# Reworked first-tile prologue, mask-based hi/lo split of the low-rank factors, a single mask-flatten DMA, and mask transpose moved ahead of the last second-layer block

A Trainium2 kernel in raw Bass, reviewed for correctness before it was run.

## The reference

~~~python
import numpy as np
import jax
import jax.numpy as jnp
def _softmax(x, axis=-1):
    return jax.nn.softmax(x, axis=axis)
def _gelu(x):
    return jax.nn.gelu(x, approximate=True)
def _silu(x):
    return jax.nn.silu(x)
def _sigmoid(x):
    return jax.nn.sigmoid(x)
def _layernorm(x, axis=-1, eps=1e-05):
    m = jnp.mean(x, axis=axis, keepdims=True)
    v = jnp.var(x, axis=axis, keepdims=True)
    return (x - m) / jnp.sqrt(v + eps)
def _scatter_add(tgt, idx, src, axis=0):
    return tgt.at[idx].add(src)
def _segment_sum(src, seg, n):
    return jax.ops.segment_sum(src, seg, n)
kernel_name = 'mk_adaln_ffn_d1_seqx_r2_b56b73'
def setup_inputs(seed: int=0):
    np.random.seed(seed)
    _w = jnp.asarray
    def _rec_inputs():
        import jax
        import jax.numpy as jnp
        _rk = jax.random.key(seed)
        x = -0.0003929 + 0.9999 * jax.random.normal(jax.random.fold_in(_rk, 1), (16, 512, 512), jnp.float32)
        _lenS = 512 - jax.random.randint(jax.random.fold_in(_rk, 7), (16,), 0, max(1, 512 // 4) + 1, jnp.int32)
        _lenS2 = 512 - jax.random.randint(jax.random.fold_in(_rk, 8), (16,), 0, max(1, 512 // 4) + 1, jnp.int32)
        fside_Bx1x1024x16_0 = 0.00222621 + 0.99962 * jax.random.normal(jax.random.fold_in(_rk, 11), (16, 1, 512, 16), jnp.float32)
        cond_1024 = -0.00745576 + 0.997402 * jax.random.normal(jax.random.fold_in(_rk, 12), (16, 512), jnp.float32)
        return (x, fside_Bx1x1024x16_0, cond_1024)
    x, fside_Bx1x1024x16_0, cond_1024 = _rec_inputs()
    def _L0_cond_setup():
        import jax, jax.numpy as jnp
        import numpy as np
        B, F_, IN, OUT, R = (32, 256, 512, 512, 16)
        key = jax.random.key(seed)
        ks = jax.random.split(key, 6)
        x = jax.random.normal(ks[0], (B, F_, IN), dtype=jnp.float32)
        u = jax.random.normal(ks[1], (B, 1, OUT, R), dtype=jnp.float32)
        v = jax.random.normal(ks[2], (B, 1, IN, R), dtype=jnp.float32)
        b = jax.random.normal(ks[3], (B, 1, OUT), dtype=jnp.float32)
        lim = 1.0 / np.sqrt(IN)
        W = jax.random.uniform(ks[4], (OUT, IN), minval=-lim, maxval=lim, dtype=jnp.float32)
        fc_bias = jax.random.uniform(ks[5], (OUT,), minval=-lim, maxval=lim, dtype=jnp.float32)
        return {'x': x, 'u': u, 'v': v, 'b': b, 'W': W, 'fc_bias': fc_bias}
    _L0_cond_all = _L0_cond_setup()
    _L0_cond_in = {k: v for k, v in _L0_cond_all.items() if k in ('W', 'fc_bias')}
    del _L0_cond_all
    def _L0_ffn_setup():
        import jax, jax.numpy as jnp
        import numpy as np
        N_BLOCKS = 16
        BLOCK = 128
        TOP_K = N_BLOCKS // 4
        key = jax.random.key(seed)
        ks = jax.random.split(key, 7)
        D, H = (512, 2048)
        s = lambda k, shape, scale: jax.random.normal(k, shape, dtype=jnp.float32) * scale
        return {'x': s(ks[0], (4, 2048, D), 1.0), 'w_router': s(ks[1], (D, N_BLOCKS), 0.03), 'b_router': s(ks[2], (N_BLOCKS,), 0.01), 'w1': s(ks[3], (H, D), 0.03), 'b1': s(ks[4], (H,), 0.01), 'w2': s(ks[5], (D, H), 0.03), 'b2': s(ks[6], (D,), 0.01)}
    _L0_ffn_all = _L0_ffn_setup()
    _L0_ffn_in = {k: v for k, v in _L0_ffn_all.items() if k in ('w_router', 'b_router', 'w1', 'b1', 'w2', 'b2')}
    del _L0_ffn_all
    return {'x': x, 'fside_Bx1x1024x16_0': fside_Bx1x1024x16_0, 'cond_1024': cond_1024, 'L0_cond_W': _L0_cond_in['W'], 'L0_cond_fc_bias': _L0_cond_in['fc_bias'], 'L0_ffn_w_router': _L0_ffn_in['w_router'], 'L0_ffn_b_router': _L0_ffn_in['b_router'], 'L0_ffn_w1': _L0_ffn_in['w1'], 'L0_ffn_b1': _L0_ffn_in['b1'], 'L0_ffn_w2': _L0_ffn_in['w2'], 'L0_ffn_b2': _L0_ffn_in['b2']}
def reference(x, fside_Bx1x1024x16_0, cond_1024, L0_cond_W, L0_cond_fc_bias, L0_ffn_w_router, L0_ffn_b_router, L0_ffn_w1, L0_ffn_b1, L0_ffn_w2, L0_ffn_b2):
    import jax
    import jax.numpy as jnp
    def _L0_cond_ref(x, u, v, b, W, fc_bias):
        import jax, jax.numpy as jnp
        import numpy as np
        B, F_, IN, OUT, R = (32, 256, 512, 512, 16)
        inch = x.shape[-1]
        r = v.shape[-1]
        z1 = jnp.einsum('bfi,bir->bfr', x, v[:, 0]) / inch
        z = jnp.einsum('bfr,bor->bfo', z1, u[:, 0]) / r
        y = jnp.einsum('bfi,oi->bfo', x, W) + fc_bias + z + b
        return jax.nn.gelu(y, approximate=False)
    def _L0_ffn_ref(x, w_router, b_router, w1, b1, w2, b2):
        import jax, jax.numpy as jnp
        import numpy as np
        N_BLOCKS = 16
        BLOCK = 128
        TOP_K = N_BLOCKS // 4
        orig_shape = x.shape
        D = orig_shape[-1]
        xf = x.reshape(-1, D)
        prob = jax.nn.softmax(xf @ w_router + b_router, axis=-1)
        _, idx = jax.lax.top_k(prob, TOP_K)
        mask = (idx[:, :, None] == jnp.arange(N_BLOCKS)[None, None, :]).any(axis=1)
        mask = mask.astype(x.dtype)
        w1b = w1.reshape(N_BLOCKS, BLOCK, D)
        b1b = b1.reshape(N_BLOCKS, BLOCK)
        w2b = jnp.transpose(w2.reshape(D, N_BLOCKS, BLOCK), (1, 2, 0))
        h = jax.nn.relu(jnp.einsum('nd,ebd->neb', xf, w1b) + b1b[None])
        y = jnp.einsum('neb,ebd,ne->nd', h, w2b, mask)
        y = y + b2[None, :]
        return y.reshape(orig_shape)
    x = x + _L0_ffn_ref(_L0_cond_ref(x, fside_Bx1x1024x16_0, fside_Bx1x1024x16_0, cond_1024[:, None, :], L0_cond_W, L0_cond_fc_bias), L0_ffn_w_router, L0_ffn_b_router, L0_ffn_w1, L0_ffn_b1, L0_ffn_w2, L0_ffn_b2)
    return x
_drawn_inputs = setup_inputs
def setup_inputs(seed=0):
    import zlib
    import numpy as np
    out = dict(_drawn_inputs(seed))
    spreads = {}
    factors = {'L0_ffn_b1': 8.0, 'L0_ffn_b2': 5.677}
    for name, (base, spread) in spreads.items():
        noise = np.random.default_rng([zlib.crc32(name.encode()), seed]).standard_normal(out[name].shape)
        drawn = base * np.exp(spread * noise) if base else spread * noise
        out[name] = jnp.asarray(drawn.astype(out[name].dtype))
    for name, factor in factors.items():
        out[name] = (out[name] * factor).astype(out[name].dtype)
    return out
~~~

## The kernel before

This version passed the check below.

~~~python
from contextlib import ExitStack
import concourse.bass as bass
from concourse import mybir
P = 128
NT = 16
D = 512
NE = 16
KC = D // P
NTOK = 512
TOPK = 4
NSTAGE = 4
NBANK = 4
NHB = 3
ALU = mybir.AluOpType
ACT = mybir.ActivationFunctionType
AX = mybir.AxisListType
F32 = mybir.dt.float32
F32R = mybir.dt.float32r
BF16 = mybir.dt.bfloat16
LOWRANK_SCALE = 1.0 / (512 * 16)
KEEP = 3.3895313892515355e38
HI, LO = 0, 1
def tensor_order():
    out = [("we", 0, k) for k in range(KC)] + [("W", 0, c) for c in range(KC)]
    out += [("r", 0), ("lt", 0), ("f1", 0, 0), ("mt", 0), ("f1", 0, 1)]
    for t in range(NT):
        more = t + 1 < NT
        for e in range(12):
            out.append(("f1", t, e + 2))
            if more and 3 <= e + 2 <= 6:
                out.append(("we", t + 1, e - 1))
            out.append(("f2", t, e))
        if more:
            out += [("f1", t, 14), ("f1", t, 15)]
            out += [("W", t + 1, c) for c in range(KC)]
            out += [("f2", t, 12), ("r", t + 1), ("f2", t, 13), ("lt", t + 1), ("f2", t, 14),
                    ("f1", t + 1, 0), ("f2", t, 15), ("mt", t + 1), ("f1", t + 1, 1)]
        else:
            out += [("f1", t, 14), ("f2", t, 12), ("f1", t, 15), ("f2", t, 13), ("f2", t, 14), ("f2", t, 15)]
    return out
def side_order(order):
    out = [("F", 0)]
    for g in order:
        kind, t = g[0], g[1]
        if kind == "f2":
            if g[2] == 15:
                out.append(("y", t))
            continue
        if kind == "f1":
            e = g[2]
            if e == 0:
                continue
            if t == 0 and e + 1 < NE:
                out.append(("ws", e + 1))
            out.append(g)
            if t + 1 < NT:
                if e == 2:
                    out.append(("F", t + 1))
                if 7 <= e <= 10:
                    out.append(("x", t + 1, e - 7))
            if e != 15 or t + 1 == NT:
                out.append(("relu", t, e))
            continue
        if kind == "W" and t == 0 and g[2] == 0:
            out += [("x", 0, k) for k in range(KC)] + [("ws", 0)]
        out.append(g)
        if kind == "W" and g[2] == KC - 1 and t > 0:
            out.append(("relu", t - 1, 15))
        if kind == "r" and t == 0:
            out.append(("ws", 1))
        if kind == "mt":
            out += [("f1", t, 0), ("relu", t, 0)]
    return out
def stage_order(side):
    out = []
    for g in side:
        if g[0] == "F":
            out.append(g)
        elif g[0] == "we":
            out.append(g)
        elif g[0] == "x":
            out.append(g)
        elif g[0] == "ws":
            out += [("ws", g[1], 0), ("ws", g[1], 1)]
        elif g[0] == "y":
            out += [("y", g[1], c) for c in range(KC)]
    return out
def adaln_ffn(nc, xT, fT, condT, wT, fcT, wrT, br, w1T, b1T, w2T, b2T, outT):
    order = tensor_order()
    side = side_order(order)
    stage = stage_order(side)
    slot_of = {g: n for n, g in enumerate(stage)}
    banked = [g for g in order if g[0] != "f2"]
    bank_of = {g: n for n, g in enumerate(banked)}
    with ExitStack() as ctx:
        def sb(name, shape, dt):
            return ctx.enter_context(nc.sbuf_tensor(name, shape, dt))
        def sem(name):
            return ctx.enter_context(nc.semaphore(name))
        w1s = sb("w1s", [P, NE, 2, D], F32R)
        w2s = sb("w2s", [P, NE, 2, D], F32R)
        wls = sb("wls", [P, KC, 2, D], F32R)
        xs = sb("xs", [P, KC, 2, NTOK], F32R)
        gs = sb("gs", [P, KC, 2, NTOK], F32R)
        hs = sb("hs", [P, NHB, 2, NTOK], F32R)
        fa = sb("fa", [P, D], F32R)
        fb = sb("fb", [P, D], F32R)
        wrs = sb("wrs", [P, KC, 2 * NE], F32R)
        stg = sb("stg", [P, NSTAGE, D], F32)
        tv = sb("tv", [P, 2, NTOK], F32)
        tg = sb("tg", [P, 2, NTOK], F32)
        lgT = sb("lgT", [2 * NE, NTOK], F32)
        mrow = sb("mrow", [NE, NTOK], BF16)
        mflat = sb("mflat", [P, 4, NTOK], BF16)
        mbc = sb("mbc", [P, 2, NTOK], BF16)
        idb = sb("idb", [P, P], BF16)
        fold = sb("fold", [2 * NE, NE], F32)
        fcb = sb("fcb", [P, KC], F32)
        cnd = sb("cnd", [P, NT, KC], F32)
        gbias = sb("gbias", [P, NT, KC], F32)
        b1c = sb("b1c", [P, NE], F32)
        b2c = sb("b2c", [P, KC], F32)
        brc = sb("brc", [2 * NE, 1], F32)
        wrf = sb("wrf", [P, KC, NE], F32)
        lmax = sb("lmax", [P, 4], F32)
        lsub = sb("lsub", [P, 4, NE], F32)
        lexp = sb("lexp", [P, 4, NE], F32)
        lsum = sb("lsum", [P, 4], F32)
        lrec = sb("lrec", [P, 4], F32)
        prob = sb("prob", [P, 4, NE + 4], F32)
        top = sb("top", [P, 4, 8], F32)
        rep = sb("rep", [P, 4, NE + 4], F32)
        keep = sb("keep", [P, 4, NE], BF16)
        yb = [ctx.enter_context(nc.psum_tensor(f"yb{c}", [P, NTOK], F32)) for c in range(KC)]
        wb = [ctx.enter_context(nc.psum_tensor(f"wb{c}", [P, NTOK], F32)) for c in range(NBANK)]
        s_ld = [sem(f"s_ld{n}") for n in range(NSTAGE)]
        s_st = [sem(f"s_st{n}") for n in range(NSTAGE)]
        s_cld = sem("s_cld")
        s_z = sem("s_z")
        s_bz = sem("s_bz")
        s_cst = sem("s_cst")
        s_gb = sem("s_gb")
        s_wrh = sem("s_wrh")
        s_wrl = sem("s_wrl")
        p_we, p_W, p_r, p_lt, p_mt = (sem(n) for n in ("p_we", "p_W", "p_r", "p_lt", "p_mt"))
        p_f1, p_f2, p_y = (sem(n) for n in ("p_f1", "p_f2", "p_y"))
        a_fa, a_fb, a_wh, a_xh, a_sh = (sem(n) for n in ("a_fa", "a_fb", "a_wh", "a_xh", "a_sh"))
        a_gel, a_relu, a_exp, a_mrow = (sem(n) for n in ("a_gel", "a_relu", "a_exp", "a_mrow"))
        v_fl, v_wa, v_wl, v_xl, v_sl = (sem(n) for n in ("v_fl", "v_wa", "v_wl", "v_xl", "v_sl"))
        v_gh, v_gl, v_t, v_l, v_lg = (sem(n) for n in ("v_gh", "v_gl", "v_t", "v_l", "v_lg"))
        v_mx, v_sub, v_k, v_keep, v_y = (sem(n) for n in ("v_mx", "v_sub", "v_k", "v_keep", "v_y"))
        g_bc = sem("g_bc")
        d_mask = sem("d_mask")
        def f2_done(t, e):
            if e == 15:
                return p_y, 4 * (t + 1)
            return p_f2, 15 * t + e + 1
        def bank_read(g):
            kind, t = g[0], g[1]
            if kind == "we":
                return v_wa, 4 * t + g[2] + 1
            if kind == "W":
                return a_gel, 4 * t + g[2] + 1
            if kind == "r":
                return v_lg, t + 1
            if kind == "lt":
                return v_sub, t + 1
            if kind == "mt":
                return a_mrow, t + 1
            return v_t, 16 * t + g[2] + 1
        def stage_read(n):
            g = stage[n]
            kind, t = g[0], g[1]
            if kind == "F":
                return v_fl, 3 * (t + 1)
            if kind == "we":
                return v_wl, 4 * t + g[2] + 1
            if kind == "x":
                return v_xl, 4 * t + g[2] + 1
            if kind == "ws":
                return v_sl, 2 * t + g[2] + 1
            return s_st[n % NSTAGE], 16 * len([m for m in range(n % NSTAGE, n + 1, NSTAGE) if stage[m][0] == "y"])
        def bank(g):
            return wb[bank_of[g] % NBANK]
        def piece(g):
            return stg[:, slot_of[g] % NSTAGE, :]
        def piece_in(g):
            n = slot_of[g]
            return s_ld[n % NSTAGE], 16 * (n // NSTAGE + 1)
        def waiter(eng):
            seen = {}
            def wait(pair):
                s, v = pair
                if v > 0 and seen.get(s.name, 0) < v:
                    seen[s.name] = v
                    eng.wait_ge(s, v)
            return wait
        block = ctx.enter_context(nc.Block())
        @block.sync
        def _(sp):
            wait = waiter(sp)
            def source(g):
                kind = g[0]
                if kind == "F":
                    return fT[g[1]]
                if kind == "we":
                    return wT[g[2]]
                if kind == "ws":
                    return (w1T, w2T)[g[2]][g[1]]
                return xT[g[1], g[2]]
            def load(n):
                if n >= NSTAGE:
                    wait(stage_read(n - NSTAGE))
                sp.dma_start(stg[:, n % NSTAGE, :], source(stage[n])).then_inc(s_ld[n % NSTAGE], 16)
            def store(n):
                _, t, c = stage[n]
                wait((v_y, 4 * t + c + 1))
                sp.dma_start(outT[t, c], stg[:, n % NSTAGE, :]).then_inc(s_st[n % NSTAGE], 16)
            for n in range(len(stage)):
                if n >= NSTAGE and stage[n - NSTAGE][0] == "y":
                    store(n - NSTAGE)
                load(n)
            for n in range(len(stage) - NSTAGE, len(stage)):
                store(n)
            for n in range(NSTAGE):
                mine = len([m for m in range(n, len(stage), NSTAGE) if stage[m][0] == "y"])
                sp.wait_ge(s_st[n], 16 * mine)
        @block.gpsimd
        def _(pool):
            wait = waiter(pool)
            pool.memset(idb[:, :], 0.0).then_inc(s_z, 1)
            pool.memset(fold[:, :], 0.0).then_inc(s_z, 1)
            wait((s_z, 2))
            pool.affine_select(out=idb[:, :], in_=idb[:, :], compare_op=ALU.not_equal, fill=1.0,
                               base=0, pattern=[[-1, P]], channel_multiplier=1).then_inc(s_cst, 1)
            pool.affine_select(out=fold[:, :], in_=fold[:, :], compare_op=ALU.not_equal, fill=1.0,
                               base=0, pattern=[[-1, NE]], channel_multiplier=1).then_inc(s_z, 1)
            wait((s_z, 3))
            pool.affine_select(out=fold[:, :], in_=fold[:, :], compare_op=ALU.not_equal, fill=1.0,
                               base=-NE, pattern=[[-1, NE]], channel_multiplier=1).then_inc(s_cst, 1)
            for i in range(NT * NE):
                t, e = divmod(i, NE)
                wait((d_mask, 64 * (t + 1)))
                if i >= 2:
                    wait((v_t, i - 1))
                q = 32 * (e // 4)
                pool.partition_broadcast(mbc[:, i % 2, :], mflat[q:q + 1, e % 4, :]).then_inc(g_bc, 1)
        @block.scalar
        def _(act):
            wait = waiter(act)
            for dst, src in ((fcb[:, :], fcT), (cnd[:, :, :], condT), (b1c[:, :], b1T), (b2c[:, :], b2T),
                             (wrf[:, :, :], wrT)):
                act.dma_start(dst, src).then_inc(s_cld, 16)
            wait((s_bz, 1))
            act.dma_start(brc[0:NE, :], br).then_inc(s_cld, 16)
            wait((s_cld, 96))
            act.activation(wrs[:, :, 0:NE], wrf[:, :, :], ACT.Copy).then_inc(s_wrh, 1)
            for g in side:
                kind, t = g[0], g[1]
                if kind == "F":
                    wait(piece_in(g))
                    wait((p_we, 4 * t))
                    act.activation(fa[:, :], piece(g), ACT.Copy).then_inc(a_fa, 1)
                    act.activation(fb[0:64, :], piece(g)[0:64, :], ACT.Copy).then_inc(a_fb, 1)
                elif kind == "we":
                    wait((v_wa, 4 * t + g[2] + 1))
                    wait((p_W, 4 * t))
                    act.activation(wls[:, g[2], HI, :], piece(g), ACT.Copy).then_inc(a_wh, 1)
                elif kind == "x":
                    wait(piece_in(g))
                    wait((p_W, 4 * t))
                    act.activation(xs[:, g[2], HI, :], piece(g), ACT.Copy).then_inc(a_xh, 1)
                elif kind == "ws":
                    for j, w in enumerate((w1s, w2s)):
                        wait(piece_in(("ws", t, j)))
                        act.activation(w[:, t, HI, :], piece(("ws", t, j)), ACT.Copy).then_inc(a_sh, 1)
                elif kind == "W":
                    n = 4 * t + g[2]
                    wait((s_gb, 1))
                    wait((v_gl, n - 1))
                    wait((p_W, n + 1))
                    act.activation(tg[:, n % 2, :], bank(g)[:, :], ACT.Gelu,
                                   bias=gbias[:, t, g[2]:g[2] + 1]).then_inc(a_gel, 1)
                elif kind == "lt":
                    wait((v_sub, t + 1))
                    act.activation(lexp[:, :, :], lsub[:, :, :], ACT.Exp).then_inc(a_exp, 1)
                elif kind == "mt":
                    wait((p_mt, t + 1))
                    wait((d_mask, 64 * t))
                    act.activation(mrow[:, :], bank(g)[0:NE, :].bitcast(BF16)[:, 0:NTOK], ACT.Copy).then_inc(a_mrow, 1)
                    wait((g_bc, NE * t))
                    wait((a_mrow, t + 1))
                    for j in range(4):
                        act.dma_start(mflat[0:97:32, j, :], mrow[j:13 + j:4, :]).then_inc(d_mask, 16)
                elif kind == "relu":
                    i = NE * t + g[2]
                    wait((v_t, i + 1))
                    if i >= NHB:
                        wait(f2_done(*divmod(i - NHB, NE)))
                    act.activation(hs[:, i % NHB, HI, :], tv[:, i % 2, :], ACT.Relu).then_inc(a_relu, 1)
        @block.vector
        def _(dve):
            wait = waiter(dve)
            chain = [0]
            def step(ins):
                chain[0] += 1
                ins.then_inc(v_k, 1)
                wait((v_k, chain[0]))
            dve.memset(brc[:, :], 0.0).then_inc(s_bz, 1)
            step(dve.memset(prob[:, :, :], -1.0))
            wait((s_cld, 96))
            dve.tensor_tensor(gbias[:, :, :], cnd[:, :, :],
                              fcb[:, :].unsqueeze(1).broadcast_to([P, NT, KC]), ALU.add).then_inc(s_gb, 1)
            wait((s_wrh, 1))
            dve.tensor_tensor(wrs[:, :, NE:2 * NE], wrf[:, :, :], wrs[:, :, 0:NE].bitcast(F32),
                              ALU.subtract).then_inc(s_wrl, 1)
            for g in side:
                kind, t = g[0], g[1]
                if kind == "F":
                    src = piece(g)
                    wait(piece_in(g))
                    wait((a_fb, t + 1))
                    dve.tensor_tensor(fb[64:128, :], src[64:128, :], fa[64:128, :].bitcast(F32),
                                      ALU.subtract).then_inc(v_fl, 1)
                    dve.tensor_tensor(fa[32:64, :], src[32:64, :], fa[32:64, :].bitcast(F32),
                                      ALU.subtract).then_inc(v_fl, 1)
                    wait((v_fl, 3 * t + 1))
                    dve.tensor_tensor(fa[96:128, :], src[96:128, :], fa[96:128, :].bitcast(F32),
                                      ALU.subtract).then_inc(v_fl, 1)
                elif kind == "we":
                    n = 4 * t + g[2]
                    wait((p_we, n + 1))
                    wait(piece_in(g))
                    dve.scalar_tensor_tensor(piece(g), bank(g)[:, :], LOWRANK_SCALE, piece(g),
                                             ALU.mult, ALU.add).then_inc(v_wa, 1)
                    wait((a_wh, n + 1))
                    dve.tensor_tensor(wls[:, g[2], LO, :], piece(g), wls[:, g[2], HI, :].bitcast(F32),
                                      ALU.subtract).then_inc(v_wl, 1)
                elif kind == "x":
                    wait((a_xh, 4 * t + g[2] + 1))
                    dve.tensor_tensor(xs[:, g[2], LO, :], piece(g), xs[:, g[2], HI, :].bitcast(F32),
                                      ALU.subtract).then_inc(v_xl, 1)
                elif kind == "ws":
                    for j, w in enumerate((w1s, w2s)):
                        wait((a_sh, 2 * t + j + 1))
                        dve.tensor_tensor(w[:, t, LO, :], piece(("ws", t, j)), w[:, t, HI, :].bitcast(F32),
                                          ALU.subtract).then_inc(v_sl, 1)
                elif kind == "W":
                    n = 4 * t + g[2]
                    wait((a_gel, n + 1))
                    wait((p_f1, NE * t))
                    dve.tensor_copy(gs[:, g[2], HI, :], tg[:, n % 2, :]).then_inc(v_gh, 1)
                    wait((v_gh, n + 1))
                    dve.tensor_tensor(gs[:, g[2], LO, :], tg[:, n % 2, :], gs[:, g[2], HI, :].bitcast(F32),
                                      ALU.subtract).then_inc(v_gl, 1)
                elif kind == "r":
                    wait((p_r, t + 1))
                    dve.tensor_scalar(lgT[:, :], bank(g)[0:2 * NE, :], brc[:, 0:1], None, ALU.add).then_inc(v_lg, 1)
                elif kind == "lt":
                    lg = bank(g)[:, 0:4 * NE].rearrange("p (q e) -> p q e", q=4)
                    wait((p_lt, t + 1))
                    dve.tensor_reduce(lmax[:, :], lg, AX.X, ALU.max).then_inc(v_mx, 1)
                    wait((v_mx, t + 1))
                    dve.tensor_tensor(lsub[:, :, :], lg, lmax[:, :].unsqueeze(2).broadcast_to([P, 4, NE]),
                                      ALU.subtract).then_inc(v_sub, 1)
                    wait((a_exp, t + 1))
                    step(dve.tensor_reduce(lsum[:, :], lexp[:, :, :], AX.X, ALU.add))
                    step(dve.reciprocal(lrec[:, :], lsum[:, :]))
                    step(dve.tensor_tensor(prob[:, :, 0:NE], lexp[:, :, :],
                                           lrec[:, :].unsqueeze(2).broadcast_to([P, 4, NE]), ALU.mult))
                    for q in range(4):
                        last = dve.max(top[:, q, :], prob[:, q, 0:NE])
                        if q < 3:
                            chain[0] += 1
                            last.then_inc(v_k, 1)
                    step(last)
                    step(dve.memset(top[:, :, TOPK:8], -1.0))
                    for q in range(4):
                        last = dve.match_replace(rep[:, q, :], top[:, q, :], prob[:, q, :], -2.0)
                        if q < 3:
                            chain[0] += 1
                            last.then_inc(v_k, 1)
                    step(last)
                    dve.tensor_scalar(keep[:, :, :], rep[:, :, 0:NE], -1.5, KEEP,
                                      ALU.is_lt, ALU.mult).then_inc(v_keep, 1)
                elif kind == "f1":
                    i = NE * t + g[2]
                    wait((p_f1, i + 1))
                    wait((g_bc, i + 1))
                    wait((v_l, i - 1))
                    dve.scalar_tensor_tensor(tv[:, i % 2, :], bank(g)[:, :], b1c[:, g[2]:g[2] + 1],
                                             mbc[:, i % 2, :], ALU.add, ALU.min).then_inc(v_t, 1)
                elif kind == "relu":
                    i = NE * t + g[2]
                    wait((a_relu, i + 1))
                    dve.scalar_tensor_tensor(hs[:, i % NHB, LO, :], tv[:, i % 2, :], 0.0,
                                             hs[:, i % NHB, HI, :].bitcast(F32), ALU.max,
                                             ALU.subtract).then_inc(v_l, 1)
                elif kind == "y":
                    for c in range(KC):
                        src = piece(("y", t, c))
                        wait(piece_in(("y", t, c)))
                        wait((p_y, 4 * t + c + 1))
                        dve.scalar_tensor_tensor(src, yb[c][:, :], b2c[:, c:c + 1], src,
                                                 ALU.add, ALU.add).then_inc(v_y, 1)
        @block.tensor
        def _(pe):
            wait = waiter(pe)
            def split3(out, pairs):
                n = 3 * len(pairs)
                terms = [(w(HI), x(HI)) for w, x in pairs] + [(w(LO), x(HI)) for w, x in pairs]
                terms += [(w(HI), x(LO)) for w, x in pairs]
                for j, (w, x) in enumerate(terms):
                    last = pe.matmul(out, w, x, start=(j == 0), stop=(j == n - 1))
                return last
            for g in order:
                kind, t = g[0], g[1]
                if kind != "f2":
                    n = bank_of[g]
                    if n >= NBANK:
                        wait(bank_read(banked[n - NBANK]))
                    out = bank(g)
                if kind == "we":
                    k = g[2]
                    wait((v_fl, 3 * (t + 1)))
                    wait((a_fb, t + 1))
                    pe.matmul(out[:, :], fa[:, k * P:(k + 1) * P], fb[:, :], start=True, stop=True).then_inc(p_we, 1)
                elif kind == "W":
                    c = g[2]
                    wait((v_wl, 4 * (t + 1)))
                    wait((v_xl, 4 * (t + 1)))
                    split3(out[:, :], [
                        (lambda h, k=k: wls[:, k, h, c * P:(c + 1) * P], lambda h, k=k: xs[:, k, h, :])
                        for k in range(KC)]).then_inc(p_W, 1)
                elif kind == "r":
                    wait((s_wrl, 1))
                    for j in range(2 * KC):
                        h, k = divmod(j, KC)
                        wait((v_gl, 4 * t + k + 1))
                        last = pe.matmul(out[0:2 * NE, :], wrs[:, k, :], gs[:, k, h, :],
                                         start=(j == 0), stop=(j == 2 * KC - 1))
                    last.then_inc(p_r, 1)
                elif kind == "lt":
                    wait((s_cst, 2))
                    wait((v_lg, t + 1))
                    for q in range(4):
                        last = pe.matmul(out[:, q * NE:(q + 1) * NE], lgT[:, q * P:(q + 1) * P], fold[:, :],
                                         start=True, stop=True)
                    last.then_inc(p_lt, 1)
                elif kind == "mt":
                    wait((v_keep, t + 1))
                    for q in range(4):
                        last = pe.transpose(out[0:NE, :].bitcast(BF16)[:, q * P:(q + 1) * P], keep[:, q, :],
                                            idb[:, :])
                    last.then_inc(p_mt, 1)
                elif kind == "f1":
                    e = g[2]
                    wait((v_gl, 4 * (t + 1)))
                    wait((v_sl, 2 * (e + 1)))
                    split3(out[:, :], [
                        (lambda h, k=k: w1s[:, e, h, k * P:(k + 1) * P], lambda h, k=k: gs[:, k, h, :])
                        for k in range(KC)]).then_inc(p_f1, 1)
                else:
                    e = g[2]
                    i = NE * t + e
                    hb = hs[:, i % NHB, :, :]
                    wait((a_relu, i + 1))
                    for c in range(KC):
                        if e == 0:
                            wait((v_y, 4 * (t - 1) + c + 1))
                        wait((v_l, i + 1))
                        for j, (a, b) in enumerate(((HI, HI), (LO, HI), (HI, LO))):
                            last = pe.matmul(yb[c][:, :], w2s[:, e, a, c * P:(c + 1) * P], hb[:, b, :],
                                             start=(e == 0 and j == 0), stop=(e == NE - 1 and j == 2))
                        if e == NE - 1:
                            last.then_inc(p_y, 1)
                    if e < NE - 1:
                        last.then_inc(p_f2, 1)
def kernel(**inputs):
    import numpy as _np
    import concourse.bacc as _bacc
    from concourse import mybir as _mybir
    from concourse.bass_utils import run_bass_kernel_spmd as _run
    a = {k: _np.asarray(v) for k, v in inputs.items()}
    def lay(v):
        return _np.ascontiguousarray(v)
    f = _np.zeros((16, 4, 32, 512), a["fside_Bx1x1024x16_0"].dtype)
    f[:, :, 0:16, :] = a["fside_Bx1x1024x16_0"][:, 0].transpose(0, 2, 1)[:, None]
    arrays = {
        "xT": lay(a["x"].transpose(0, 2, 1).reshape(16, 4, 128, 512)),
        "fT": f.reshape(16, 128, 512),
        "condT": lay(a["cond_1024"].reshape(16, 4, 128).transpose(2, 0, 1)),
        "wT": lay(a["L0_cond_W"].transpose(1, 0).reshape(4, 128, 512)),
        "fcT": lay(a["L0_cond_fc_bias"].reshape(4, 128).transpose(1, 0)),
        "wrT": lay(a["L0_ffn_w_router"].reshape(4, 128, 16).transpose(1, 0, 2)),
        "br": lay(a["L0_ffn_b_router"].reshape(16, 1)),
        "w1T": lay(a["L0_ffn_w1"].reshape(16, 128, 4, 128).transpose(0, 3, 2, 1).reshape(16, 128, 512)),
        "b1T": lay(a["L0_ffn_b1"].reshape(16, 128).transpose(1, 0)),
        "w2T": lay(a["L0_ffn_w2"].transpose(1, 0).reshape(16, 128, 512)),
        "b2T": lay(a["L0_ffn_b2"].reshape(4, 128).transpose(1, 0)),
    }
    nc = _bacc.Bacc("TRN2", target_bir_lowering=False, num_devices=1, dynamic_dma_scratch_size=1024)
    args = [nc.dram_tensor(n, v.shape, _mybir.dt.from_np(v.dtype), kind="ExternalInput").ap()
            for n, v in arrays.items()]
    args.append(nc.dram_tensor("outT", (16, 4, 128, 512), _mybir.dt.float32, kind="ExternalOutput").ap())
    adaln_ffn(nc, *args)
    r = _run(nc, [arrays], core_ids=[0])
    return _np.ascontiguousarray(r.results[0]["outT"].reshape(16, 512, 512).transpose(0, 2, 1))
~~~

## The change

The change shortens the start of the kernel. The first x tile is loaded into the idle `tv` and `tg` buffers, constants are prepared later, and the first layer-1 product runs k-outer over four open PSUM banks as its pieces arrive.
The low-rank factor is split with one ScalarE copy and two full-height VectorE instructions that use a per-quadrant 0/-1 mask, in place of two copies and three quadrant-wise subtractions.
The four DMAs that spread the expert mask become one. The mask transpose for the next tile is issued before the last second-layer block, so that its round trip is hidden.

~~~diff
--- before.py
+++ after.py
@@ -33,16 +33,22 @@
         if more:
             out += [("f1", t, 14), ("f1", t, 15)]
             out += [("W", t + 1, c) for c in range(KC)]
             out += [("f2", t, 12), ("r", t + 1), ("f2", t, 13), ("lt", t + 1), ("f2", t, 14),
-                    ("f1", t + 1, 0), ("f2", t, 15), ("mt", t + 1), ("f1", t + 1, 1)]
+                    ("f1", t + 1, 0), ("mt", t + 1), ("f2", t, 15), ("f1", t + 1, 1)]
         else:
             out += [("f1", t, 14), ("f2", t, 12), ("f1", t, 15), ("f2", t, 13), ("f2", t, 14), ("f2", t, 15)]
     return out
 def side_order(order):
-    out = [("F", 0)]
+    out = [("F", 0), ("we", 0, 0), ("we", 0, 1), ("we", 0, 2), ("xh", 0, 0), ("xh", 0, 1), ("xh", 0, 2),
+           ("we", 0, 3), ("xh", 0, 3)]
+    out += [("wl", 0, k) for k in range(KC)] + [("xl", 0, k) for k in range(KC)] + [("const", 0), ("ws", 0)]
     for g in order:
         kind, t = g[0], g[1]
+        if kind == "we":
+            if t > 0:
+                out += [g, ("wl", t, g[2])]
+            continue
         if kind == "f2":
             if g[2] == 15:
                 out.append(("y", t))
             continue
@@ -56,14 +62,12 @@
             if t + 1 < NT:
                 if e == 2:
                     out.append(("F", t + 1))
                 if 7 <= e <= 10:
-                    out.append(("x", t + 1, e - 7))
+                    out += [("xh", t + 1, e - 7), ("xl", t + 1, e - 7)]
             if e != 15 or t + 1 == NT:
                 out.append(("relu", t, e))
             continue
-        if kind == "W" and t == 0 and g[2] == 0:
-            out += [("x", 0, k) for k in range(KC)] + [("ws", 0)]
         out.append(g)
         if kind == "W" and g[2] == KC - 1 and t > 0:
             out.append(("relu", t - 1, 15))
         if kind == "r" and t == 0:
@@ -77,9 +81,9 @@
         if g[0] == "F":
             out.append(g)
         elif g[0] == "we":
             out.append(g)
-        elif g[0] == "x":
+        elif g[0] == "xh" and g[1] > 0:
             out.append(g)
         elif g[0] == "ws":
             out += [("ws", g[1], 0), ("ws", g[1], 1)]
         elif g[0] == "y":
@@ -132,8 +136,11 @@
         rep = sb("rep", [P, 4, NE + 4], F32)
         keep = sb("keep", [P, 4, NE], BF16)
         yb = [ctx.enter_context(nc.psum_tensor(f"yb{c}", [P, NTOK], F32)) for c in range(KC)]
         wb = [ctx.enter_context(nc.psum_tensor(f"wb{c}", [P, NTOK], F32)) for c in range(NBANK)]
+        msk = sb("msk", [P, 2], F32)
+        s_x0 = [sem(f"s_x0{k}") for k in range(KC)]
+        s_msk = sem("s_msk")
         s_ld = [sem(f"s_ld{n}") for n in range(NSTAGE)]
         s_st = [sem(f"s_st{n}") for n in range(NSTAGE)]
         s_cld = sem("s_cld")
         s_z = sem("s_z")
@@ -143,9 +150,9 @@
         s_wrh = sem("s_wrh")
         s_wrl = sem("s_wrl")
         p_we, p_W, p_r, p_lt, p_mt = (sem(n) for n in ("p_we", "p_W", "p_r", "p_lt", "p_mt"))
         p_f1, p_f2, p_y = (sem(n) for n in ("p_f1", "p_f2", "p_y"))
-        a_fa, a_fb, a_wh, a_xh, a_sh = (sem(n) for n in ("a_fa", "a_fb", "a_wh", "a_xh", "a_sh"))
+        a_fh, a_wh, a_xh, a_sh = (sem(n) for n in ("a_fh", "a_wh", "a_xh", "a_sh"))
         a_gel, a_relu, a_exp, a_mrow = (sem(n) for n in ("a_gel", "a_relu", "a_exp", "a_mrow"))
         v_fl, v_wa, v_wl, v_xl, v_sl = (sem(n) for n in ("v_fl", "v_wa", "v_wl", "v_xl", "v_sl"))
         v_gh, v_gl, v_t, v_l, v_lg = (sem(n) for n in ("v_gh", "v_gl", "v_t", "v_l", "v_lg"))
         v_mx, v_sub, v_k, v_keep, v_y = (sem(n) for n in ("v_mx", "v_sub", "v_k", "v_keep", "v_y"))
@@ -171,21 +178,25 @@
         def stage_read(n):
             g = stage[n]
             kind, t = g[0], g[1]
             if kind == "F":
-                return v_fl, 3 * (t + 1)
+                return v_fl, 2 * (t + 1)
             if kind == "we":
                 return v_wl, 4 * t + g[2] + 1
-            if kind == "x":
+            if kind == "xh":
                 return v_xl, 4 * t + g[2] + 1
             if kind == "ws":
                 return v_sl, 2 * t + g[2] + 1
             return s_st[n % NSTAGE], 16 * len([m for m in range(n % NSTAGE, n + 1, NSTAGE) if stage[m][0] == "y"])
         def bank(g):
             return wb[bank_of[g] % NBANK]
         def piece(g):
+            if g[:2] == ("xh", 0):
+                return (tv, tg)[g[2] // 2][:, g[2] % 2, :]
             return stg[:, slot_of[g] % NSTAGE, :]
         def piece_in(g):
+            if g[:2] == ("xh", 0):
+                return s_x0[g[2]], 16
             n = slot_of[g]
             return s_ld[n % NSTAGE], 16 * (n // NSTAGE + 1)
         def waiter(eng):
             seen = {}
@@ -216,8 +227,11 @@
                 _, t, c = stage[n]
                 wait((v_y, 4 * t + c + 1))
                 sp.dma_start(outT[t, c], stg[:, n % NSTAGE, :]).then_inc(s_st[n % NSTAGE], 16)
             for n in range(len(stage)):
+                if n == NSTAGE:
+                    for k in range(KC):
+                        sp.dma_start(piece(("xh", 0, k)), xT[0, k]).then_inc(s_x0[k], 16)
                 if n >= NSTAGE and stage[n - NSTAGE][0] == "y":
                     store(n - NSTAGE)
                 load(n)
             for n in range(len(stage) - NSTAGE, len(stage)):
@@ -239,9 +253,9 @@
             pool.affine_select(out=fold[:, :], in_=fold[:, :], compare_op=ALU.not_equal, fill=1.0,
                                base=-NE, pattern=[[-1, NE]], channel_multiplier=1).then_inc(s_cst, 1)
             for i in range(NT * NE):
                 t, e = divmod(i, NE)
-                wait((d_mask, 64 * (t + 1)))
+                wait((d_mask, 16 * (t + 1)))
                 if i >= 2:
                     wait((v_t, i - 1))
                 q = 32 * (e // 4)
                 pool.partition_broadcast(mbc[:, i % 2, :], mflat[q:q + 1, e % 4, :]).then_inc(g_bc, 1)
@@ -252,22 +266,22 @@
                              (wrf[:, :, :], wrT)):
                 act.dma_start(dst, src).then_inc(s_cld, 16)
             wait((s_bz, 1))
             act.dma_start(brc[0:NE, :], br).then_inc(s_cld, 16)
-            wait((s_cld, 96))
-            act.activation(wrs[:, :, 0:NE], wrf[:, :, :], ACT.Copy).then_inc(s_wrh, 1)
             for g in side:
                 kind, t = g[0], g[1]
-                if kind == "F":
+                if kind == "const":
+                    wait((s_cld, 96))
+                    act.activation(wrs[:, :, 0:NE], wrf[:, :, :], ACT.Copy).then_inc(s_wrh, 1)
+                elif kind == "F":
                     wait(piece_in(g))
                     wait((p_we, 4 * t))
-                    act.activation(fa[:, :], piece(g), ACT.Copy).then_inc(a_fa, 1)
-                    act.activation(fb[0:64, :], piece(g)[0:64, :], ACT.Copy).then_inc(a_fb, 1)
+                    act.activation(fb[:, :], piece(g), ACT.Copy).then_inc(a_fh, 1)
                 elif kind == "we":
                     wait((v_wa, 4 * t + g[2] + 1))
                     wait((p_W, 4 * t))
                     act.activation(wls[:, g[2], HI, :], piece(g), ACT.Copy).then_inc(a_wh, 1)
-                elif kind == "x":
+                elif kind == "xh":
                     wait(piece_in(g))
                     wait((p_W, 4 * t))
                     act.activation(xs[:, g[2], HI, :], piece(g), ACT.Copy).then_inc(a_xh, 1)
                 elif kind == "ws":
@@ -285,14 +299,13 @@
                     wait((v_sub, t + 1))
                     act.activation(lexp[:, :, :], lsub[:, :, :], ACT.Exp).then_inc(a_exp, 1)
                 elif kind == "mt":
                     wait((p_mt, t + 1))
-                    wait((d_mask, 64 * t))
+                    wait((d_mask, 16 * t))
                     act.activation(mrow[:, :], bank(g)[0:NE, :].bitcast(BF16)[:, 0:NTOK], ACT.Copy).then_inc(a_mrow, 1)
                     wait((g_bc, NE * t))
                     wait((a_mrow, t + 1))
-                    for j in range(4):
-                        act.dma_start(mflat[0:97:32, j, :], mrow[j:13 + j:4, :]).then_inc(d_mask, 16)
+                    act.dma_start(mflat[0:97:32, :, :], mrow[:, :]).then_inc(d_mask, 16)
                 elif kind == "relu":
                     i = NE * t + g[2]
                     wait((v_t, i + 1))
                     if i >= NHB:
@@ -306,40 +319,40 @@
                 chain[0] += 1
                 ins.then_inc(v_k, 1)
                 wait((v_k, chain[0]))
             dve.memset(brc[:, :], 0.0).then_inc(s_bz, 1)
+            for q in range(4):
+                dve.memset(msk[32 * q:32 * q + 32, 0:1], -1.0 if q % 2 else 0.0).then_inc(s_msk, 1)
+                dve.memset(msk[32 * q:32 * q + 32, 1:2], -1.0 if q >= 2 else 0.0).then_inc(s_msk, 1)
             step(dve.memset(prob[:, :, :], -1.0))
-            wait((s_cld, 96))
-            dve.tensor_tensor(gbias[:, :, :], cnd[:, :, :],
-                              fcb[:, :].unsqueeze(1).broadcast_to([P, NT, KC]), ALU.add).then_inc(s_gb, 1)
-            wait((s_wrh, 1))
-            dve.tensor_tensor(wrs[:, :, NE:2 * NE], wrf[:, :, :], wrs[:, :, 0:NE].bitcast(F32),
-                              ALU.subtract).then_inc(s_wrl, 1)
             for g in side:
                 kind, t = g[0], g[1]
-                if kind == "F":
-                    src = piece(g)
-                    wait(piece_in(g))
-                    wait((a_fb, t + 1))
-                    dve.tensor_tensor(fb[64:128, :], src[64:128, :], fa[64:128, :].bitcast(F32),
-                                      ALU.subtract).then_inc(v_fl, 1)
-                    dve.tensor_tensor(fa[32:64, :], src[32:64, :], fa[32:64, :].bitcast(F32),
-                                      ALU.subtract).then_inc(v_fl, 1)
-                    wait((v_fl, 3 * t + 1))
-                    dve.tensor_tensor(fa[96:128, :], src[96:128, :], fa[96:128, :].bitcast(F32),
-                                      ALU.subtract).then_inc(v_fl, 1)
+                if kind == "const":
+                    wait((s_cld, 96))
+                    dve.tensor_tensor(gbias[:, :, :], cnd[:, :, :],
+                                      fcb[:, :].unsqueeze(1).broadcast_to([P, NT, KC]), ALU.add).then_inc(s_gb, 1)
+                    wait((s_wrh, 1))
+                    dve.tensor_tensor(wrs[:, :, NE:2 * NE], wrf[:, :, :], wrs[:, :, 0:NE].bitcast(F32),
+                                      ALU.subtract).then_inc(s_wrl, 1)
+                elif kind == "F":
+                    wait((s_msk, 8))
+                    wait((a_fh, t + 1))
+                    for j, dst in enumerate((fa, fb)):
+                        dve.scalar_tensor_tensor(dst[:, :], fb[:, :].bitcast(F32), msk[:, j:j + 1], piece(g),
+                                                 ALU.mult, ALU.add).then_inc(v_fl, 1)
                 elif kind == "we":
                     n = 4 * t + g[2]
                     wait((p_we, n + 1))
                     wait(piece_in(g))
                     dve.scalar_tensor_tensor(piece(g), bank(g)[:, :], LOWRANK_SCALE, piece(g),
                                              ALU.mult, ALU.add).then_inc(v_wa, 1)
-                    wait((a_wh, n + 1))
-                    dve.tensor_tensor(wls[:, g[2], LO, :], piece(g), wls[:, g[2], HI, :].bitcast(F32),
+                elif kind == "wl":
+                    wait((a_wh, 4 * t + g[2] + 1))
+                    dve.tensor_tensor(wls[:, g[2], LO, :], piece(("we", t, g[2])), wls[:, g[2], HI, :].bitcast(F32),
                                       ALU.subtract).then_inc(v_wl, 1)
-                elif kind == "x":
+                elif kind == "xl":
                     wait((a_xh, 4 * t + g[2] + 1))
-                    dve.tensor_tensor(xs[:, g[2], LO, :], piece(g), xs[:, g[2], HI, :].bitcast(F32),
+                    dve.tensor_tensor(xs[:, g[2], LO, :], piece(("xh", t, g[2])), xs[:, g[2], HI, :].bitcast(F32),
                                       ALU.subtract).then_inc(v_xl, 1)
                 elif kind == "ws":
                     for j, w in enumerate((w1s, w2s)):
                         wait((a_sh, 2 * t + j + 1))
@@ -402,8 +415,25 @@
                         wait(piece_in(("y", t, c)))
                         wait((p_y, 4 * t + c + 1))
                         dve.scalar_tensor_tensor(src, yb[c][:, :], b2c[:, c:c + 1], src,
                                                  ALU.add, ALU.add).then_inc(v_y, 1)
+        def first_layer1(pe, wait):
+            outs = [bank(("W", 0, c)) for c in range(KC)]
+            for a, b, w_in, x_in in ((HI, HI, a_wh, a_xh), (LO, HI, v_wl, a_xh)):
+                for k in range(KC):
+                    wait((w_in, k + 1))
+                    wait((x_in, k + 1))
+                    for c in range(KC):
+                        if a == HI and k == 0:
+                            wait(bank_read(banked[bank_of[("W", 0, c)] - NBANK]))
+                        pe.matmul(outs[c][:, :], wls[:, k, a, c * P:(c + 1) * P], xs[:, k, b, :],
+                                  start=(a == HI and k == 0), stop=False)
+            wait((v_xl, KC))
+            for c in range(KC):
+                for k in range(KC):
+                    last = pe.matmul(outs[c][:, :], wls[:, k, HI, c * P:(c + 1) * P], xs[:, k, LO, :],
+                                     start=False, stop=(k == KC - 1))
+                last.then_inc(p_W, 1)
         @block.tensor
         def _(pe):
             wait = waiter(pe)
             def split3(out, pairs):
@@ -414,17 +444,20 @@
                     last = pe.matmul(out, w, x, start=(j == 0), stop=(j == n - 1))
                 return last
             for g in order:
                 kind, t = g[0], g[1]
+                if kind == "W" and t == 0:
+                    if g[2] == 0:
+                        first_layer1(pe, wait)
+                    continue
                 if kind != "f2":
                     n = bank_of[g]
                     if n >= NBANK:
                         wait(bank_read(banked[n - NBANK]))
                     out = bank(g)
                 if kind == "we":
                     k = g[2]
-                    wait((v_fl, 3 * (t + 1)))
-                    wait((a_fb, t + 1))
+                    wait((v_fl, 2 * (t + 1)))
                     pe.matmul(out[:, :], fa[:, k * P:(k + 1) * P], fb[:, :], start=True, stop=True).then_inc(p_we, 1)
                 elif kind == "W":
                     c = g[2]
                     wait((v_wl, 4 * (t + 1)))
~~~

## The check

The check is the build for the chip, then a run in the instruction-level simulator with its race detector on. The run must end, and the outputs must be finite and agree with the reference within bounds. The ways it can end:

A. it passes
B. a data race: two accesses to the same memory (SBUF, PSUM or DRAM) that nothing orders, a PSUM bank conflict among them
C. a semaphore race: a wait that different increments can meet, or an increment or clear that is not ordered with a wait and can change what the wait sees
D. deadlock or hang: instructions wait on each other for ever, whether the build finds the cycle, the simulator stops, or the run times out
E. NaN or inf turns up in an output or on the way
F. wrong values: finite, but they differ from the reference by more than the check allows
G. a read of memory that was never written or still holds another tile's data, or an access out of bounds
H. the build refuses the kernel: no space, an operand or instruction that the hardware rules do not allow, or a check of the builder such as low-precision accumulation
I. the chip stops the program with an error

## The review, before the run

**`fa`/`fb` split (least trust).** ScalarE writes `fb` and raises `a_fh`. VectorE then runs `for j, dst in enumerate((fa, fb))` with `fb[:, :].bitcast(F32)` as an input both times.
- The first instruction reads all of `fb`. The second overwrites all of `fb`. No wait stands between them.
- Both only increment `v_fl`, and the only waits before them are `s_msk` and `a_fh`.
- The old block had the same hazard on `fa[96:128]` and guarded it with `wait((v_fl, 3 * t + 1))`, which is now gone.
- The VectorE write-after-read on `tv` still has `wait((v_l, i - 1))`.
- A stream engine taking instructions in order should not corrupt values here. A detector that orders instructions only through completed semaphores reports a race at t = 0. The missing line is a wait on `v_fl >= 2*t + 1` before the second instruction.

**Values of the split.** `msk` column 0 is -1 in quadrants 1 and 3; column 1 is -1 in quadrants 2 and 3. `fa` becomes hi, lo, hi, lo and `fb` becomes hi, hi, lo, lo, as before. Multiplying by 0 or -1 is exact. Eight memsets match `wait((s_msk, 8))`.

**Other `fa`/`fb` ordering.** ScalarE waits for `p_we` 4t before refilling `fb`, and VectorE follows through `a_fh`. TensorE and the stage slot wait for `v_fl` 2(t+1), matching two increments per tile.

**x tile 0 in `tv`/`tg`.** Each of the four loads has its own semaphore `s_x0[k]`. ScalarE waits on it; VectorE follows through `a_xh`. The first gelu into `tg` waits for `p_W`, which TensorE raises only after `wait((v_xl, KC))`. The first `tv` write waits for `p_f1`, later still. Safe.

**First layer 1.** Banks 0 to 3 each wait for `v_wa` c+1 before their first matmul. `start` is set once per bank, and the four groups sit in separate banks. HI operands wait for `a_wh` and `a_xh`, LO operands for `v_wl` and `v_xl`. `p_W` rises four times, after each bank's last matmul.

**Prologue progress.** Stage entries 0 to 3 are F and we0 to we2. Entry 4 (we3) waits for `v_fl` 2; entries 5 to 8 wait for `v_wl` 1 to 4. VectorE finishes all `we` before any `wl`, and ScalarE's `a_wh` needs only `v_wa`. No cycle. The last four stage entries are still `y`, as the final stores require.

**Reordered `mt`.** TensorE's `mt` needs `v_keep`, already produced by `lt`. VectorE now does `f1(t+1,0)` and its relu before `y(t)`. That relu needs f2(t,13), issued earlier. f2(t,15) needs relu(t,15), which both side engines do before `lt`. f2(t+1,0) waits for `v_y`, and `y(t)` precedes `f1(t+1,1)`. `f2` takes no rotating bank, so bank numbering is unchanged.

**Mask DMA.** `mflat[0:97:32, :, :]` is [4,4,512] and `mrow[:, :]` is [16,512]. Row-major order sends row e to partition 32*(e//4), slot e%4, which is what the broadcast reads. Counts fall from 64 to 16 per tile at all waits. The Trainium skill's "DMA: Bandwidth & Descriptors" page takes partitions from dim 0 only, and both sides obey that as written. The doubt is whether the builder accepts unequal shapes, or splits the source's partition dim to match. This is the second weakest place.

**Space and semaphores.** SBUF comes to about 225.4 kB of 229.4 kB per partition, with 1 kB of DMA scratch; `msk` adds 8 bytes. About 53 semaphores are used.

**Numerics.** Layer 1 keeps the HI·HI, LO·HI, HI·LO order. The hi parts of `fa` and `fb` are now rounded by VectorE instead of ScalarE. The term is scaled by 1/8192, so any effect is small.

Chances: A 40%, B 44%, C 1%, D 2%, E 1%, F 2%, G 1%, H 8%, I 1%.

Forecast: B.

## The result

The version passed the check.

## Why

**`fa`/`fb` split.** Two instructions run per tile, in the order `enumerate((fa, fb))`.
- Both come after the waits on `s_msk` and `a_fh`, so ScalarE's hi copy in `fb` is complete.
- The first reads all of `fb` and writes `fa`. The second reads `fb` and overwrites it in place. This is a write after a read on one in-order engine, not a read of a result still in flight.
- The simulator's race detector did not reject the pair. No run above isolates the rule it applies.
- The Trainium skill ("VectorE: DVE Perf Modes") reports stale data for same-engine reads after writes. It reports none for this direction.

The order carries the values. Had `fb` come first, its quadrant 3 would already hold lo, and `fa` there would become x − lo, which is hi again. With `fa` first, `msk` gives hi, lo, hi, lo and hi, hi, lo, lo.

**Counts on `v_fl`.** Two increments per tile match `return v_fl, 2 * (t + 1)` and `wait((v_fl, 2 * (t + 1)))`. A leftover factor of 3 in `stage_read` would hang. SP's stage entry 4 (we3) would wait for 3 with only 2 available, and VectorE's fourth `we` would never get its data.

**x tile 0 in `tv`/`tg`.** Each load has its own `s_x0[k]`.
- `first_layer1` runs `wait((v_xl, KC))` before any `p_W`, and the gelu that overwrites `tg` waits on `p_W`.
- The first write to `tv` waits on `p_f1`, which follows `v_gl`, the gelu and `p_W`.
- Raising `p_W` before the x LO products could let gelu read an unfinished sum. Its write to `tg` would still stand behind `wait((s_gb, 1))`, which VectorE raises in `const`, after its `xl` subtractions.

**Open groups in layer 1.** The four outputs are `wb[0]` to `wb[3]`, each a full bank. One `start` per bank clears only that bank. `wait(bank_read(banked[bank_of[("W", 0, c)] - NBANK]))` holds each `start` until VectorE has read the low-rank product there.

**Prologue order.** On VectorE all four `we` precede every `wl`; in tile 0 ScalarE's `we` copies wait only on `v_wa`, and its x copies only on their loads. If a `wl` wait stood before the last `we` while ScalarE's matching copy stood behind that `we`, the two could block each other. Here nothing points backwards.

**Mask DMA.** One transfer per tile adds 16 to `d_mask`, and both waits use 16. With the old 64 in Pool's wait, tile 0's broadcasts would never start.
- Row-major order puts expert row e at partition 32·(e//4), slot e%4, as the old four DMAs did.
- A wrong mapping would select wrong experts. The comparison passed, and the build accepted [4,4,512] against [16,512].

**`mt` before `f2(t,15)`.** `side_order` derives from `order`, so `y(t)` moves behind `f1(t+1,0)` and its relu on the side engines.
- That f1 needs `g_bc`, which needs the mask DMA and `p_mt`. TensorE now issues `mt` before `f2(t,15)`, so neither order waits on the other.
- Of the second-layer blocks, the relu waits for none later than f2(t,13), issued earlier.
- If TensorE had kept the old order while the side engines used the new one, TensorE would still progress, because f2(t,15) needs only relu(t,15). Not run.

**Rounding.** Hi in `fa` and `fb` is now written by VectorE, while lo is x minus ScalarE's copy. The evidence does not show whether both round alike; the pass shows only that the result stays within bounds.

## On a chip

The simulator pass leaves open whether the second VectorE instruction's write to `fb` always trails the first one's reads on silicon; the skill's VectorE page gives stale-data measurements for same-engine reads after writes and none for this direction. The mask DMA keeps the dim-0 rule of the skill's DMA page if `mrow` keeps its 16 partitions in dim 0, but an access pattern split into two partition dims would mis-address on the chip, and the lowered form is not shown. Neither was run on a chip above.

## The review in hindsight

The forecast was B, and the version passed. The step that went wrong is "A detector that orders instructions only through completed semaphores reports a race at t = 0." It took for granted that the detector would report this pair, whose second instruction reads the same `fb[:, :].bitcast(F32)` as the first and overwrites it in place.

The support offered was the removed `wait((v_fl, 3 * t + 1))` and the surviving `wait((v_l, i - 1))`. Guards in code that passed show that a wait was present, not that the check demands it. No version above had failed for lack of one.

Two facts in view pointed to right values. The review itself wrote "A stream engine taking instructions in order should not corrupt values here", and the skill's same-engine warning concerns reads after writes. Neither proves how the detector behaves, so A was not certain beforehand.

The rest held up: the `v_fl` and `d_mask` counts, reuse of `tv` and `tg`, open groups in four banks, the reordered `mt`, and the expert mapping. Its second doubt, the unequal DMA shapes, was accepted by the build.

## What to carry to other kernels

When a change drops a wait between two instructions of one engine, name the hazard first. On VectorE a read after a write can come back stale without a wait, by the skill's measurements, while here a write after a read passed the simulator without one where the second instruction reads the same view as the first and overwrites it in place, which does not settle what a chip does. Do not infer what a check demands from waits that earlier code happened to contain. When a change alters the number of increments per trip, recount every wait on that semaphore, including slot-release helpers such as `stage_read`.
